# A change to a kernel

A Trainium2 kernel in raw Bass. Each change is traced through the code before it is run; then its result is given, and at the end why.

## The inputs

From the reference program:

~~~python
kernel_name = 'mk_seq_preln_d1_jaxref_r8_d2fe36'
~~~

The reference program's inputs, by name, type and shape:

~~~text
L0_attn_x: float32 [32, 256, 128]
L0_attn_norm_weight: float32 [128]
L0_attn_w_qkv: float32 [3072, 128]
L0_attn_w_out: float32 [128, 1024]
L0_attn_persist_mem: float32 [16, 4, 64]
L0_ffn_wf: float32 [128, 128]
L0_ffn_uf: float32 [128, 128]
L0_ffn_bf: float32 [128]
L0_ffn_wi: float32 [128, 128]
L0_ffn_ui: float32 [128, 128]
L0_ffn_bi: float32 [128]
L0_ffn_wc: float32 [128, 128]
L0_ffn_uc: float32 [128, 128]
L0_ffn_bc: float32 [128]
L0_ffn_wo: float32 [128, 128]
L0_ffn_uo: float32 [128, 128]
L0_ffn_bo: float32 [128]
L0_ffn_in_c: float32 [128]
~~~

## The kernel

This version passes the check below. Parts that the changes do not touch are left out, as marked.

~~~python
import concourse.bass as bass
from concourse import mybir
from contextlib import ExitStack
NB, NT, D = 32, 256, 128
NH, DH, NPM = 16, 64, 4
DI = NH * DH
P = 128
NPAIR = NH // 2
QT = NT // P
NKEY = NT + NPM
NEND = NKEY - 2 * P
Q1 = P - NPM
QE = NT - NEND
SCOL = NT + (NT - Q1)
CHUNKS = [(0, 0, 0), (1, Q1, NT)]
SW0 = P + NPM
WS = 64.0
RS = 256.0
LOWEST = -3e38
EPS_LN = 1e-5
EPS_RMS = 1.1920928955078125e-07
GATES = 3
CONSTS = [("cos", 2 * NT), ("sin", 2 * NT), ("ident", P), ("mask_q", SW0 + NKEY), ("mask_end", NH * NEND),
# ... lines 24 to 31 left out
def wait(eng, sem, count):
    if isinstance(count, int) and count <= 0:
        return
    eng.wait_ge(sem, count)
def build(nc, x, x_last, w_qkv_t, w_out_t, norm_w, pm_k, pm_v, ffn_w, ffn_b, bo_row, consts, out):
    f32, f16, bf16 = mybir.dt.float32, mybir.dt.float16, mybir.dt.bfloat16
    ALU = mybir.AluOpType
    ACT = mybir.ActivationFunctionType
    AX = mybir.AxisListType
    CS, NCONST = const_slices()
    ctx = ExitStack()
    with ctx:
        def sb(name, shape, dt):
            return ctx.enter_context(nc.sbuf_tensor(name, shape, dt))
        def sem(name):
            return ctx.enter_context(nc.semaphore(name))
        x_sb = sb("x_sb", [P, NB, QT * D], f32)
# ... lines 49 to 65 left out
        ident_f = sb("ident_f", [P, P], f32)
# ... lines 67 to 80 left out
        sh = sb("sh", [P, QT + 1, 6], f32)
        sh_mv = sb("sh_mv", [P, QT + 1, 2], f32)
# ... lines 83 to 94 left out
        qk = sb("qk", [P, NH, 2 * NKEY], f32)
        k_end = sb("k_end", [P, 2, NPAIR * NEND], f32)
        qk_h = sb("qk_h", [P, NPAIR, 2 * NKEY], f16)
        v_sb = sb("v_sb", [P, 2, DI], f32)
        v_end = sb("v_end", [NPAIR * NEND, DI], f32)
        top = sb("top", [P, QT, 2, 64], f32)
        masked = sb("masked", [P, SW0 + NKEY], bf16)
        prob = sb("prob", [P, 4, 2, SCOL], f32)
        prob_end = sb("prob_end", [NPAIR * NEND, 2, NPAIR, NEND], f32)
# ... lines 104 to 109 left out
        sx_mv = sb("sx_mv", [P, QT, 2], f32)
        sx_b = sb("sx_b", [P, QT], f32)
        sx_r = sb("sx_r", [P, QT], f32)
        xn = sb("xn", [P, QT * D], f32)
        xt_hi = sb("xt_hi", [P, NT], f16)
# ... lines 115 to 122 left out
        v_end_dram = nc.dram_tensor("v_end_scratch", [P, DI], f32, kind="Internal").ap()
        bank = [ctx.enter_context(nc.psum_tensor(f"bank{i}", [P, 512], f32)) for i in range(8)]
# ... lines 125 to 129 left out
        ps_misc = bank[7]
        S = {n: sem(n) for n in (
# ... lines 132 to 139 left out
        DVE_H, DVE_B, DVE_C, POOL_H = 1, 2, 5, 6
        SHUF = [i ^ 1 for i in range(32)]
# ... lines 142 to 146 left out
        def at3(t, b):
            return t[:, b, :] if isinstance(b, int) else t[:, bass.ds(b, 1), :].rearrange("p o n -> p (o n)")
        def at3s(t, b, lo, hi):
            return t[:, b, lo:hi] if isinstance(b, int) else t[:, bass.ds(b, 1), lo:hi].rearrange("p o n -> p (o n)")
        def iterations(eng, body):
            for j in (0, 1, 2):
                body(j, True, True, j >= 1, j >= 2)
            with eng.Fori(3, NB - 1) as j:
                body(j, True, True, True, True)
            body(NB - 1, False, True, True, True)
            body(NB, False, False, True, True)
            body(NB + 1, False, False, False, True)
        OWN = (slice(0, 64), slice(64, 128))
        block = ctx.enter_context(nc.Block())
        @block.sync
        def _(sp):
            sp.dma_start(x_end[:, :], x_last).then_inc(S["ld_end"], 16)
            for i in range(nchunk):
                sp.dma_start(x_sb[:, i * xb:(i + 1) * xb, :].rearrange("p b (q d) -> p b q d", q=QT),
                             x_d[:, i * xb:(i + 1) * xb, :, :]).then_inc(ld_x[i], 16)
            sp.dma_start(v_sb[0:NPM, 0, :], pm_v).then_inc(S["ld_pm"], 16)
            sp.dma_start(wo_sb[:, :, :], w_out_t.rearrange("(c p) d -> p c d", p=P)).then_inc(S["ld_wo"], 16)
            sp.wait_ge(S["ve_copied"], 2)
            sp.dma_start(v_end_dram, raw[:, 0:4, :].rearrange("p c n -> p (c n)")).then_inc(S["ve_stored"], 16)
            sp.wait_ge(S["ve_stored"], 16)
            def body(j, h, a, b, c):
                if not a:
                    return
                wait(sp, S["pv_ready"], NPAIR * j)
                src = v_end_dram[NEND * j:NEND * j + NEND, :] if isinstance(j, int) else v_end_dram[bass.ds(j * NEND, NEND), :]
                for s in range(NPAIR):
                    sp.dma_start(v_end[s * NEND:(s + 1) * NEND, :], src).then_inc(S["v_end"], 16)
            iterations(nc.sync, body)
            for g in range(8):
                sp.wait_ge(S["fin_out"], g + 1)
                sp.dma_start(out_d[:, 4 * g:4 * g + 4, :, :],
                             x_sb[:, 4 * g:4 * g + 4, :].rearrange("p b (q d) -> p b q d", q=QT)).then_inc(S["stored"], 16)
            sp.wait_ge(S["stored"], 16 * 8)
        @block.gpsimd
        def _(pool):
            G = nc.gpsimd
            G.memset(expo[:, :], -0.5).then_inc(S["casts_pool"], 1)
            G.memset(top[:, :, :, :], 0.0).then_inc(S["casts_pool"], 1)
            G.memset(pm_parts[:, :], 0.0).then_inc(S["casts_pool"], 1)
            G.memset(h_hi[:, 0:NPM], 0.0).then_inc(S["casts_pool"], 1)
            G.memset(h_lo[:, 0:NPM], 0.0).then_inc(S["casts_pool"], 1)
            G.memset(bo_one[:, :], WS).then_inc(S["casts_pool"], 1)
            G.memset(eps[:, :], EPS_LN).then_inc(S["casts_pool"], 1)
            G.memset(eps_rms[:, :], EPS_RMS).then_inc(S["casts_pool"], 1)
            def factors(n, count, base):
                pool.wait_ge(S["h_stats"], count)
                v = sh_mv[:, 0:n, 1]
                u, r1, r2 = (t[:, 0:n] for t in (sh_u, sh_r1, sh_r2))
                k = [base]
                def link(ins):
                    k[0] = k[0] + 1
                    ins.then_inc(S["pool_h"], 1)
                    pool.wait_ge(S["pool_h"], k[0])
                link(G.tensor_tensor(u, v, eps[:, 0:n], ALU.add))
                link(G.tensor_tensor(r1, u, expo[:, 0:n], ALU.pow))
                link(G.tensor_tensor(u, r1, r1, ALU.mult))
                link(G.tensor_tensor(u, u, v, ALU.mult))
                link(G.tensor_tensor(u, u, eps_rms[:, 0:n], ALU.add))
                link(G.tensor_tensor(r2, u, expo[:, 0:n], ALU.pow))
                G.tensor_tensor(sh_r[:, 0:n], r1, r2, ALU.mult).then_inc(S["h_rstd"], 1)
            pool.wait_ge(S["casts_pool"], 8)
            factors(QT + 1, 1, 0)
            def body(j, h, a, b, c):
                bj, cj = j - 1, j - 2
                for s in range(NPAIR):
                    if a:
                        pool.wait_ge(S["qk_read"], NPAIR * j + s + 1)
                        G.tensor_tensor(rope_b[:, s % 2, :], rope_b[:, s % 2, :], sin[:, :], ALU.mult).then_inc(S["rope_mul"], 1)
                        pool.wait_ge(S["rope_mul"], NPAIR * j + s + 1)
                        G.tensor_tensor(rope_a[:, s % 4, :], rope_a[:, s % 4, :], rope_b[:, s % 2, :],
                                        ALU.add).then_inc(S["rope_sum"], 1)
                    if b:
                        pool.wait_ge(S["exp_done"], NH * bj + 2 * s + 2)
                        G.tensor_tensor(gate_col[:, s:s + 1], expo[:, 0:1], expo[:, 0:1], ALU.mult)
                        c0 = prob[:, s % 4, :, 0:P]
                        c1 = prob[:, s % 4, :, NT:NT + P]
                        G.affine_select(out=c0, in_=c0, compare_op=ALU.is_ge, fill=0.0, base=NPM,
                                        pattern=[[0, 2], [1, P]], channel_multiplier=-1)
                        G.affine_select(out=c1, in_=c1, compare_op=ALU.is_ge, fill=0.0, base=0,
                                        pattern=[[0, 2], [1, P]], channel_multiplier=-1).then_inc(S["causal_done"], 1)
                    if h and s == 3:
                        factors(QT, j + 2, POOL_H * (j + 1))
                    if c and s == 2:
                        pool.wait_ge(S["sx_done"], cj + 1)
                        G.tensor_tensor(sx_b[:, :], sx_mv[:, :, 1], eps[:, 0:QT], ALU.add).then_inc(S["pool_b"], 1)
                        pool.wait_ge(S["pool_b"], cj + 1)
                        G.tensor_tensor(sx_r[:, :], sx_b[:, :], expo[:, 0:QT], ALU.pow).then_inc(S["sx_rstd"], 1)
            iterations(nc.gpsimd, body)
        @block.scalar
        def _(act):
            A = nc.scalar
# ... lines 243 to 249 left out
            act.wait_ge(S["ld_w"], 16)
            A.activation(w_hi[:, :], w_raw, ACT.Copy, scale=WS).then_inc(S["casts_act"], 1)
            act.wait_ge(S["ld_small"], 80)
            fr = f_raw.rearrange("p (g n) -> p g n", g=8)
            A.activation(f_hi[:, 0:4, :], fr[:, 0:4, :], ACT.Copy, scale=WS).then_inc(S["casts_act"], 1)
            A.activation(f_hi[:, 4:8, :], fr[:, 4:8, :], ACT.Copy, scale=WS / 2).then_inc(S["casts_act"], 1)
            A.activation(bias_half[:, :], bias_raw[:, 0:2], ACT.Copy, scale=0.5).then_inc(S["casts_act"], 1)
            act.wait_ge(S["ld_c"], 16)
            def const(name):
                return c_raw[:, CS[name][0]:CS[name][1]]
# ... lines 260 to 271 left out
            def h_high(count, read=0):
                act.wait_ge(S["h_tr"], count)
                wait(act, S["v_ready"], read)
                A.activation(h_hi[:, NPM:NKEY], ps_st[0][:, 0:NT], ACT.Copy, scale=nw[:, :]).then_inc(S["h_hi_done"], 1)
# ... lines 276 to 282 left out
            def hi(j, s):
                act.wait_ge(S["rope_sum"], NPAIR * j + s + 1)
                wait(act, S["sm_ready"], NH * (j - 1) + 2 * s + 2)
                A.activation(qk_h[:, s, :].rearrange("p (u n) -> p u n", u=2)[:, :, 0:NT],
                             rope_a[:, s % 4, :].rearrange("p (u n) -> p u n", u=2), ACT.Copy).then_inc(S["hi_done"], 1)
            def full(j, s):
                wait(act, S["st_ready"], NH * (j - 1) + 2 * s + 2)
                if isinstance(j, int) and j == 0 and s == 0:
                    act.wait_ge(S["casts_dve"], 5)
                for e in range(2):
                    h, own = 2 * s + e, OWN[e]
                    ins = A.activation(qk[own, h, 0:2 * (NT + NPM)].rearrange("p (u n) -> p u n", u=2)[:, :, 0:NT],
                                       rope_a[own, s % 4, :].rearrange("p (u n) -> p u n", u=2), ACT.Copy)
                ins.then_inc(S["qk_done"], 1)
            def exp(bj, h):
                s = h // 2
                act.wait_ge(S["st_ready"], NH * bj + h + 1)
                if h % 2 == 0:
                    wait(act, S["sum_ready"], 4 * bj + (s - 4) // 2 + 1)
                if h == 0:
                    wait(act, S["pv_ready"], NPAIR * bj)
                    wait(act, S["end_summed"], bj)
                    A.activation(prob_end[:, :, :, :].rearrange("p e s q -> p (e s q)"),
                                 ps_st[0][0:NPAIR * NEND, SCOL:SCOL + NH * NEND], ACT.Exp).then_inc(S["end_exp"], 1)
                A.activation(prob[:, s % 4, h % 2, :], ps_st[h % 2][:, 0:SCOL], ACT.Exp).then_inc(S["exp_done"], 1)
            def raw_copy(bj, s):
                act.wait_ge(S["pv_ready"], NPAIR * bj + s + 1)
                if s == 0:
                    wait(act, S["y_ready"], bj)
                if isinstance(bj, int) and bj == 0 and s == 0:
                    act.wait_ge(S["ve_stored"], 16)
                A.activation(raw[:, s, :], ps_pv[:, 0:NT], ACT.Copy, scale=1.0 / RS).then_inc(S["raw_done"], 1)
            def body(j, h, a, b, c):
                bj, cj = j - 1, j - 2
                for s in range(NPAIR):
                    if b:
                        exp(bj, 2 * s)
                        exp(bj, 2 * s + 1)
                    if a and s >= 1:
                        hi(j, s - 1)
                        full(j, s - 1)
                    if c and s == 3:
                        act.wait_ge(S["xt_ready"], cj + 1)
                        wait(act, S["gate_ready"], 2 * cj)
                        A.activation(xt_hi[:, :], ps_misc[:, 0:NT], ACT.Copy).then_inc(S["xt_hi_done"], 1)
                    if b and s >= 1:
                        raw_copy(bj, s - 1)
                    if c and s == 5:
                        act.wait_ge(S["gate_ready"], 2 * cj + 1)
                        wait(act, S["state_done"], cj)
                        A.activation(th[:, 0, :], ps_misc[:, 0:NT], ACT.Tanh, bias=bias_half[:, 0:1],
                                     scale=0.5 / WS)
                        A.activation(th[:, 1, :], ps_misc[:, NT:2 * NT], ACT.Tanh, bias=bias_half[:, 1:2],
                                     scale=0.5 / WS).then_inc(S["gate_read"], 1)
                        act.wait_ge(S["gate_ready"], 2 * cj + 2)
                        A.activation(th[:, 2, :], ps_proj[0][:, 0:NT], ACT.Tanh, bias=bias_raw[:, 2:3],
                                     scale=1.0 / WS)
                        A.activation(at3(pre, cj), ps_proj[0][:, NT:2 * NT], ACT.Copy).then_inc(S["gate_read"], 1)
                if a:
                    def value_copy(n):
                        act.wait_ge(S["v_ready"], 4 * j + n + 1)
                        if n == 0:
                            wait(act, S["pv_ready"], NPAIR * j)
                        A.activation(v_sb[:, n // 2, (n % 2) * 512:(n % 2) * 512 + 512], ps_proj[n % 2][:, :], ACT.Copy,
                                     scale=1.0 / WS).then_inc(S["v_done"], 1)
                    hi(j, NPAIR - 1)
                    value_copy(0)
                    value_copy(1)
                    full(j, NPAIR - 1)
                    act.wait_ge(S["qk_done"], NPAIR * j + NPAIR)
                    wait(act, S["st_ready"], NH * (j - 1) + 1)
                    for e in range(2):
                        ins = A.activation(k_end[OWN[e], e, :].rearrange("p (s n) -> p s n", s=NPAIR),
                                           qk[OWN[e], e::2, NKEY + QE:NKEY + NT], ACT.Copy)
                    ins.then_inc(S["k_end_done"], 1)
                    value_copy(2)
                    value_copy(3)
                if h:
                    h_high(j + 2, 4 * j + 4)
                if b:
                    raw_copy(bj, NPAIR - 1)
                if a:
                    act.wait_ge(S["top_tr"], j + 1)
                    for e in range(2):
                        ins = A.activation(qk[OWN[1 - e], e::2, 0:NT],
                                           ps_misc[OWN[1 - e], 0:NT].unsqueeze(1).to_broadcast([64, NPAIR, NT]), ACT.Copy)
                    ins.then_inc(S["top_copied"], 1)
            iterations(nc.scalar, body)
            act.wait_ge(S["cf_ready"], 1)
            A.copy(cf[:, :], ps_misc[:, 0:NT]).then_inc(S["cf_done"], 1)
            for g in range(8):
                act.wait_ge(S["fin_sum"], g + 1)
# ... lines 375 to 377 left out
        def _(dve):
            V = nc.vector
            chain = [0]
            def link(ins):
                chain[0] += 1
                ins.then_inc(S["dve_pro"], 1)
                dve.wait_ge(S["dve_pro"], chain[0])
            dve.wait_ge(S["casts_act"], 1)
            V.scalar_tensor_tensor(w_lo[:, :], w_raw, WS, w_hi[:, :], ALU.mult, ALU.subtract).then_inc(S["casts_dve"], 1)
            dve.wait_ge(S["casts_act"], 3)
            fr = f_raw.rearrange("p (g n) -> p g n", g=8)
            V.scalar_tensor_tensor(f_lo[:, 0:4, :], fr[:, 0:4, :], WS, f_hi[:, 0:4, :], ALU.mult,
                                   ALU.subtract).then_inc(S["casts_dve"], 1)
            V.scalar_tensor_tensor(f_lo[:, 4:8, :], fr[:, 4:8, :], WS / 2, f_hi[:, 4:8, :], ALU.mult,
                                   ALU.subtract).then_inc(S["casts_dve"], 1)
            dve.wait_ge(S["casts_pool"], 3)
            dve.wait_ge(S["casts_act"], 16)
            pk = pmk_raw[:, :].rearrange("p (c n) -> p c n", c=NPAIR)
# ... lines 396 to 413 left out
            def moments(src, mv, n):
                for q in range(n):
                    last = V.bn_aggr(mv[:, q, :], src[:, q, :])
                return last
            def normalise(q, src):
                return V.tensor_scalar(xn0[:, q * D:(q + 1) * D], src, sh_mv[:, q, 0:1], sh_r[:, q:q + 1],
                                       ALU.subtract, ALU.mult)
            def h_low(count):
                dve.wait_ge(S["h_hi_done"], count)
                V.scalar_tensor_tensor(h_lo[:, NPM:NKEY], ps_st[0][:, 0:NT], nw[:, :], h_hi[:, NPM:NKEY],
                                       ALU.mult, ALU.subtract).then_inc(S["h_lo_done"], 1)
# ... lines 425 to 436 left out
            V.scalar_tensor_tensor(h_end[:, 1, :], ps_sum[:, 0:P], nw[:, :], h_end[:, 0, :],
                                   ALU.mult, ALU.subtract).then_inc(S["end_done"], 1)
            h_low(1)
            for i in range(1, nchunk):
                dve.wait_ge(ld_x[i], 16)
            def body(j, h, a, b, c):
                bj, cj = j - 1, j - 2
                kh, kb, kc = [0], [0], [0]
                def carry_wait(column):
                    V.tensor_tensor(carry[:, column:column + 1], expo[:, 0:1], expo[:, 0:1], ALU.mult)
                def link_h(ins):
                    kh[0] += 1
                    ins.then_inc(S["dve_h"], 1)
                    dve.wait_ge(S["dve_h"], DVE_H * j + kh[0])
                def link_b(ins):
                    kb[0] += 1
                    ins.then_inc(S["dve_b"], 1)
                    dve.wait_ge(S["dve_b"], DVE_B * bj + kb[0])
                def link_c(ins):
                    kc[0] += 1
                    ins.then_inc(S["dve_c"], 1)
                    dve.wait_ge(S["dve_c"], DVE_C * cj + kc[0])
                def maxima(h):
                    dve.wait_ge(S["sm_ready"], NH * j + h + 1)
                    if h == 0:
                        wait(dve, S["top_tr"], j)
                        if isinstance(j, int) and j == 0:
                            dve.wait_ge(S["casts_pool"], 2)
                    carry_wait(h)
                    for q, c0, n in ((0, 0, SW0), (1, SW0, NKEY)):
                        ins = V.tensor_tensor_reduce(masked[:, c0:c0 + n], ps_sm[:, c0:c0 + n], mask_q[:, c0:c0 + n], 1.0,
                                                     LOWEST, ALU.add, ALU.max, top[:, q, 0, h:h + 1])
                    ins.then_inc(S["max_done"], 1)
                def divide(n):
                    dve.wait_ge(S["r_ready"], 4 * cj + n + 1)
                    if n == 0:
                        dve.wait_ge(S["raw_done"], NPAIR * cj + NPAIR)
                    r = (ps_pv, ps_sum)[n % 2]
                    o = raw[:, 2 * n:2 * n + 2, :].rearrange("p c n -> p (c n)")
                    V.tensor_tensor(o, r[:, :], o, ALU.mult).then_inc(S["norm_done"], 1)
                for s in range(NPAIR):
                    if a:
                        dve.wait_ge(S["qk_proj"], NPAIR * j + s + 1)
                        wait(dve, S["qk_done"], NPAIR * j + s - 3)
                        wait(dve, S["rope_sum"], NPAIR * j + s - 1)
                        V.tensor_tensor(rope_a[:, s % 4, :], ps_proj[s % 2][:, :], cos[:, :], ALU.mult)
                        V.stream_shuffle(rope_b[:, s % 2, :], ps_proj[s % 2][:, :], SHUF).then_inc(S["qk_read"], 1)
                        if s >= 2:
                            maxima(2 * s - 4)
                    if b and s == 0:
                        dve.wait_ge(S["end_exp"], bj + 1)
                        wait(dve, S["sum_ready"], 4 * bj)
                        V.tensor_reduce(prob_end_sum[:, :, :], prob_end[:, :, :, :].rearrange("p e s q -> p e q s"), AX.X,
                                        ALU.add).then_inc(S["end_summed"], 1)
                    if c and s <= 1:
                        divide(2 * s)
                        divide(2 * s + 1)
                    if a and s >= 2:
                        maxima(2 * s - 3)
                    if c and s == 1:
                        dve.wait_ge(S["y_ready"], cj + 1)
                        V.tensor_tensor(at3(x_sb, cj), ps_misc[:, 0:QT * D], at3(x_sb, cj), ALU.add).then_inc(S["x1_done"], 1)
                        dve.wait_ge(S["x1_done"], cj + 1)
                        carry_wait(NH)
                        V.bn_stats(sx[:, 0, :], at3s(x_sb, cj, 0, D))
                        link_c(V.bn_stats(sx[:, 1, :], at3s(x_sb, cj, D, 2 * D)))
                        carry_wait(NH + 1)
                        moments(sx, sx_mv, QT).then_inc(S["sx_done"], 1)
                    if h and s == 2:
                        dve.wait_ge(S["h_xn"], j + 1)
                        V.bn_stats(sh[:, 0, :], at3s(x_sb, j + 1, 0, D))
                        link_h(V.bn_stats(sh[:, 1, :], at3s(x_sb, j + 1, D, 2 * D)))
                        carry_wait(NH + 2)
                        moments(sh, sh_mv, QT).then_inc(S["h_stats"], 1)
                    if h and s == 5:
                        dve.wait_ge(S["h_rstd"], j + 2)
                        dve.wait_ge(S["h_tr"], j + 1)
                        for q in range(QT):
                            last = normalise(q, at3s(x_sb, j + 1, q * D, (q + 1) * D))
                        last.then_inc(S["h_xn"], 1)
                    if c and s == 2:
                        dve.wait_ge(S["sx_rstd"], cj + 1)
                        wait(dve, S["xt_ready"], cj)
                        for q in range(QT):
                            last = V.tensor_scalar(xn[:, q * D:(q + 1) * D], at3s(x_sb, cj, q * D, (q + 1) * D),
                                                   sx_mv[:, q, 0:1], sx_r[:, q:q + 1], ALU.subtract, ALU.mult)
                        last.then_inc(S["xn_ready"], 1)
                    if c and s == 4:
                        dve.wait_ge(S["xt_hi_done"], cj + 1)
                        V.tensor_tensor(xt_lo[:, :], ps_misc[:, 0:NT], xt_hi[:, :], ALU.subtract).then_inc(S["xt_lo_done"], 1)
                    if c and s == 6:
                        dve.wait_ge(S["gate_read"], 2 * cj + 2)
                        link_c(V.scalar_tensor_tensor(ga[:, :], th[:, 0, :], 1.0, c2[:, :], ALU.add, ALU.mult))
                        link_c(V.scalar_tensor_tensor(gb[:, :], th[:, 1, :], 1.0, th[:, 2, :], ALU.add, ALU.mult))
                        link_c(V.scalar_tensor_tensor(c2[:, :], ga[:, :], 0.5, gb[:, :], ALU.mult, ALU.add))
                        link_c(V.tensor_copy(c_hi[:, :], c2[:, :]))
                        V.tensor_tensor(c_lo[:, :], c2[:, :], c_hi[:, :], ALU.subtract).then_inc(S["state_done"], 1)
                if a:
                    for n in range(12, NH):
                        maxima(n)
                    dve.wait_ge(S["max_done"], NH * j + NH)
                    V.tensor_copy(top[:, :, 1, 0:NH], top[:, :, 0, 0:NH]).then_inc(S["top_done"], 1)
                if h:
                    h_low(j + 2)
                if b:
                    dve.wait_ge(S["sum_ready"], 4 * bj + 4)
                    link_b(V.reciprocal(linv[:, :], ps_sum[:, 0:NT]))
                    link_b(V.tensor_copy(linv_hi[:, :], linv[:, :]))
                    V.tensor_tensor(linv_lo[:, :], linv[:, :], linv_hi[:, :], ALU.subtract).then_inc(S["linv_done"], 1)
                assert not h or kh[0] == DVE_H
                assert not b or kb[0] == DVE_B
# ... lines 548 to 550 left out
            def fin_add(g):
                v = pre[:, 4 * g:4 * g + 4, :]
                V.tensor_tensor(v, v, cf[:, :].unsqueeze(1).to_broadcast([P, 4, QT * D]), ALU.add).then_inc(S["fin_sum"], 1)
            def fin_res(g):
                dve.wait_ge(S["fin_tanh"], g + 1)
                v = pre[:, 4 * g:4 * g + 4, :]
                o = x_sb[:, 4 * g:4 * g + 4, :]
                V.tensor_tensor(o, o, v, ALU.add).then_inc(S["fin_out"], 1)
            fin_add(0)
            for g in range(1, 8):
# ... lines 561 to 564 left out
        def _(pe):
            T = nc.tensor
            pe.wait_ge(S["casts_act"], 16)
            def transpose_x(j):
                pe.wait_ge(S["h_xn"], j + 1)
                for q in range(QT):
                    last = T.transpose(ps_st[0][:, q * P:(q + 1) * P], xn0[:, q * D:(q + 1) * D], ident_f[:, :])
                last.then_inc(S["h_tr"], 1)
# ... lines 573 to 578 left out
            SPLIT = [(0, 0), (0, 1), (1, 0)]
            H, W, FW = (h_hi, h_lo), (w_hi, w_lo), (f_hi, f_lo)
# ... lines 581 to 587 left out
            def project(j, s):
                if s == 0:
                    pe.wait_ge(S["h_lo_done"], j + 1)
                if s >= 2:
                    pe.wait_ge(S["qk_read"], NPAIR * j + s - 1)
                else:
                    wait(pe, S["v_done"], 4 * j - 1 + s)
                for u in range(2):
                    col = u * DI + s * P
                    for i, (p, q) in enumerate(SPLIT):
                        last = T.matmul(ps_proj[s % 2][:, u * NT:(u + 1) * NT], W[q][:, col:col + P],
                                        H[p][:, NPM:NKEY], start=(i == 0), stop=(i == 2))
                last.then_inc(S["qk_proj"], 1)
            def values(j, n):
                if n < 2:
                    pe.wait_ge(S["qk_read"], NPAIR * j + 7 + n)
                else:
                    pe.wait_ge(S["v_done"], 4 * j + n - 1)
                kc, col = n // 2, 2 * DI + (n % 2) * 512
                for i, (p, q) in enumerate(SPLIT):
                    last = T.matmul(ps_proj[n % 2][:, :], H[p][:, kc * P:kc * P + P], W[q][:, col:col + 512],
                                    start=(i == 0), stop=(i == 2 and kc == 1))
                if kc == 0:
                    last = T.matmul(ps_proj[n % 2][:, :], sel_pm[:, :], pm_parts[:, (n % 2) * 512:(n % 2) * 512 + 512],
                                    start=False, stop=True)
                last.then_inc(S["v_ready"], 1)
            def scores_for_max(j, h):
                s, e = h // 2, h % 2
                if e == 0:
                    pe.wait_ge(S["hi_done"], NPAIR * j + s + 1)
                wait(pe, S["max_done"], NH * j + h)
                for q, c0, n in ((0, 0, SW0), (1, SW0, NKEY)):
                    last = T.matmul(ps_sm[:, c0:c0 + n], qk_h[OWN[e], s, q * P:(q + 1) * P], qk_h[OWN[e], s, NT:NT + n],
                                    start=True, stop=True)
                last.then_inc(S["sm_ready"], 1)
            def transpose_max(j):
                pe.wait_ge(S["top_done"], j + 1)
                wait(pe, S["gate_read"], 2 * (j - 2) + 1)
                for q in range(QT):
                    last = T.transpose(ps_misc[:, q * P:(q + 1) * P], top[:, q, :, :].rearrange("p a b -> p (a b)"),
                                       ident_f[:, :])
                last.then_inc(S["top_tr"], 1)
            def scores_t(bj, h):
                s, e = h // 2, h % 2
                if h == 0:
                    pe.wait_ge(S["top_copied"], bj + 1)
                if e == 0:
                    pe.wait_ge(S["qk_done"], NPAIR * bj + s + 1)
                wait(pe, S["exp_done"], NH * bj + h - 1)
                ps = ps_st[e]
                for kc, q0, c0 in CHUNKS:
                    last = T.matmul(ps[:, c0:c0 + NT - q0], qk[:, h, NT + kc * P:NT + (kc + 1) * P], qk[:, h, q0:NT],
                                    start=True, stop=True)
                if h == 0:
                    pe.wait_ge(S["k_end_done"], bj + 1)
                    n = NPAIR * NEND
                    for e in range(2):
                        o = ps[0:n, SCOL + e * n:SCOL + (e + 1) * n]
                        T.matmul(o, k_end[:, e, :], qk[:, e::2, QE:NT], start=True, stop=False)
                        last = T.matmul(o, ident_b[:, 0:n], mask_end[:, e * n:(e + 1) * n], start=False, stop=True)
                last.then_inc(S["st_ready"], 1)
            def attend(bj, s):
                pe.wait_ge(S["causal_done"], NPAIR * bj + s + 1)
                wait(pe, S["raw_done"], NPAIR * bj + s)
                if s == 0:
                    pe.wait_ge(S["v_done"], 4 * bj + 4)
                    pe.wait_ge(S["v_end"], 16 * NPAIR * (bj + 1))
                    wait(pe, S["norm_done"], 4 * bj)
                for kc, q0, c0 in CHUNKS:
                    for e in range(2):
                        col = (2 * s + e) * DH
                        T.matmul(ps_pv[64 * e:64 * e + 64, q0:NT], v_sb[:, kc, col:col + DH],
                                 prob[:, s % 4, e, c0:c0 + NT - q0], start=(kc == 0), stop=False)
                for e in range(2):
                    col = (2 * s + e) * DH
                    last = T.matmul(ps_pv[64 * e:64 * e + 64, QE:NT], v_end[:, col:col + DH], prob_end[:, e, s, :],
                                    start=False, stop=True)
                last.then_inc(S["pv_ready"], 1)
            def sums(bj, g):
                for kc, q0, c0 in CHUNKS:
                    for r in range(4):
                        last = T.matmul(ps_sum[32 * r:32 * r + 32, q0:NT], ones_sum[:, g, :],
                                        prob[:, (2 * g + r // 2) % 4, r % 2, c0:c0 + NT - q0],
                                        start=(g == 0 and kc == 0), stop=False, skip_group_check=True)
                if g == 3:
                    pe.wait_ge(S["end_summed"], bj + 1)
                    for e in range(2):
                        last = T.matmul(ps_sum[:, QE:NT], ones_end[0:NPAIR * NEND, e, :], prob_end_sum[:, e, :],
                                        start=False, stop=(e == 1), skip_group_check=True)
                last.then_inc(S["sum_ready"], 1)
            def spread(bj, n):
                if n == 0:
                    pe.wait_ge(S["linv_done"], bj + 1)
                    pe.wait_ge(S["raw_done"], NPAIR * bj + NPAIR)
                if n >= 2:
                    pe.wait_ge(S["norm_done"], 4 * bj + n - 1)
                r = (ps_pv, ps_sum)[n % 2]
                for u in range(2):
                    T.matmul(r[:, u * NT:(u + 1) * NT], sel_pair[:, 2 * n + u, :], linv_hi[:, :], start=True, stop=False)
                    last = T.matmul(r[:, u * NT:(u + 1) * NT], sel_pair[:, 2 * n + u, :], linv_lo[:, :],
                                    start=False, stop=True)
                last.then_inc(S["r_ready"], 1)
            def project_out(bj, n, b):
                pe.wait_ge(S["norm_done"], 4 * bj + n + 1)
                if n == 0 and b:
                    pe.wait_ge(S["top_copied"], bj + 2)
                for s in (2 * n, 2 * n + 1):
                    for q in range(QT):
                        last = T.matmul(ps_misc[:, q * D:(q + 1) * D], raw[:, s, q * P:(q + 1) * P], wo_sb[:, s, :],
                                        start=(s == 0 and q == 0), stop=(s == NPAIR - 1 and q == QT - 1),
                                        skip_group_check=True)
                if n == 3:
                    last.then_inc(S["y_ready"], 1)
            def transpose_xn(cj):
                pe.wait_ge(S["xn_ready"], cj + 1)
                for q in range(QT):
                    last = T.transpose(ps_misc[:, q * P:(q + 1) * P], xn[:, q * D:(q + 1) * D], ident_f[:, :])
                last.then_inc(S["xt_ready"], 1)
            def gates(j, cj, a):
                pe.wait_ge(S["xt_lo_done"], cj + 1)
                wait(pe, S["state_done"], cj)
                X, C = (xt_hi, xt_lo), (c_hi, c_lo)
                if a:
                    pe.wait_ge(S["qk_read"], NPAIR * j + 5)
                for g in range(GATES):
                    o = (ps_misc, ps_proj[0])[g // 2][:, (g % 2) * NT:(g % 2) * NT + NT]
                    for i, (p, q) in enumerate(SPLIT):
                        T.matmul(o, FW[q][:, g, :], X[p][:, :], start=(i == 0), stop=False)
                    for i, (p, q) in enumerate(SPLIT):
                        last = T.matmul(o, FW[q][:, 4 + g, :], C[p][:, :], start=False, stop=(i == 2))
                    if g == 1:
                        last.then_inc(S["gate_ready"], 1)
                for t in range(QT):
                    for i, (p, q) in enumerate(SPLIT):
                        last = T.matmul(ps_proj[0][:, NT + t * D:NT + (t + 1) * D], X[p][:, t * P:(t + 1) * P],
                                        FW[q][:, 3, :], start=(i == 0), stop=(i == 2))
                last.then_inc(S["gate_ready"], 1)
            def body(j, h, a, b, c):
                bj, cj = j - 1, j - 2
                for s in range(NPAIR):
                    if a:
                        if c and s == 6:
                            pe.wait_ge(S["gate_read"], 2 * cj + 2)
                        project(j, s)
                        if s >= 2:
                            scores_for_max(j, 2 * s - 4)
                    if c and s == 1:
                        project_out(cj, 1, b)
                        spread(cj, 3)
# ... lines 737 to 744 left out
                    if c and s == 1:
                        project_out(cj, 2, b)
                        project_out(cj, 3, b)
                    if b and s >= 1:
                        attend(bj, s - 1)
                        if s in (2, 4, 6):
                            sums(bj, s // 2 - 1)
                    if a and s >= 2:
                        scores_for_max(j, 2 * s - 3)
                    if c and s == 3:
                        transpose_xn(cj)
                    if c and s == 5:
                        gates(j, cj, a)
                for n in range(4):
                    if a:
                        scores_for_max(j, 12 + n)
                        values(j, n)
                    if b and n == 1:
                        attend(bj, NPAIR - 1)
                if h:
                    wait(pe, S["exp_done"], NH * bj + NH - 1)
                    transpose_x(j + 1)
                if b:
                    sums(bj, 3)
                if a:
                    transpose_max(j)
            iterations(nc.tensor, body)
            pe.wait_ge(S["state_done"], NB)
            C = (c_hi, c_lo)
# ... lines 774 to 779 left out
def constants():
# ... lines 781 to 783 left out
    def put(name, a):
        c[:a.shape[0], cols[name][0]:cols[name][1]] = a
# ... lines 786 to 791 left out
    put("cos", np.concatenate([np.tile(np.cos(ang), (2, 1)) * f for f in both], axis=1))
    put("sin", np.concatenate([np.tile(np.sin(ang) * sign, (2, 1)) * f for f in both], axis=1))
# ... lines 794 to 802 left out
    put("mask_end", np.tile(np.where(own, 0.0, -1e30), (1, 2)))
# ... lines 804 to 824 left out
def kernel(**inputs):
# ... lines 826 to 847 left out
    args = [nc.dram_tensor(k, v.shape, mb.dt.from_np(v.dtype), kind="ExternalInput").ap() for k, v in arrays.items()]
    args.append(nc.dram_tensor("out", (NB, NT, D), mb.dt.float32, kind="ExternalOutput").ap())
# ... lines 850 to 853 left out
~~~

## The check

Each version is built for the chip and then run in the instruction-level simulator with its race detector on. The run must end, and the outputs must be finite and agree with the reference within bounds. A version can fail by a data race, a semaphore race, a deadlock, NaN or inf, wrong values, a read of memory that it has not written, or a refusal by the build. The simulator fills memory that was never written with NaN and refuses most reads of bytes that still belong to an earlier tile.

## Change 1, to the kernel above

~~~diff
--- before.py
+++ after.py
@@ -97,7 +97,7 @@
         qk_h = sb("qk_h", [P, NPAIR, 2 * NKEY], f16)
         v_sb = sb("v_sb", [P, 2, DI], f32)
         v_end = sb("v_end", [NPAIR * NEND, DI], f32)
-        top = sb("top", [P, QT, 2, 64], f32)
+        top = sb("top", [P, 2, QT, 2, 64], f32)
         masked = sb("masked", [P, SW0 + NKEY], bf16)
         prob = sb("prob", [P, 4, 2, SCOL], f32)
         prob_end = sb("prob_end", [NPAIR * NEND, 2, NPAIR, NEND], f32)
@@ -186,7 +186,7 @@
         def _(pool):
             G = nc.gpsimd
             G.memset(expo[:, :], -0.5).then_inc(S["casts_pool"], 1)
-            G.memset(top[:, :, :, :], 0.0).then_inc(S["casts_pool"], 1)
+            G.memset(top[:, :, :, :, :], 0.0).then_inc(S["casts_pool"], 1)
             G.memset(pm_parts[:, :], 0.0).then_inc(S["casts_pool"], 1)
             G.memset(h_hi[:, 0:NPM], 0.0).then_inc(S["casts_pool"], 1)
             G.memset(h_lo[:, 0:NPM], 0.0).then_inc(S["casts_pool"], 1)
@@ -229,7 +229,7 @@
                                         pattern=[[0, 2], [1, P]], channel_multiplier=-1)
                         G.affine_select(out=c1, in_=c1, compare_op=ALU.is_ge, fill=0.0, base=0,
                                         pattern=[[0, 2], [1, P]], channel_multiplier=-1).then_inc(S["causal_done"], 1)
-                    if h and s == 3:
+                    if h and s == 0:
                         factors(QT, j + 2, POOL_H * (j + 1))
                     if c and s == 2:
                         pool.wait_ge(S["sx_done"], cj + 1)
@@ -299,12 +299,21 @@
                 act.wait_ge(S["st_ready"], NH * bj + h + 1)
                 if h % 2 == 0:
                     wait(act, S["sum_ready"], 4 * bj + (s - 4) // 2 + 1)
-                if h == 0:
+                if h == 2:
                     wait(act, S["pv_ready"], NPAIR * bj)
                     wait(act, S["end_summed"], bj)
                     A.activation(prob_end[:, :, :, :].rearrange("p e s q -> p (e s q)"),
                                  ps_st[0][0:NPAIR * NEND, SCOL:SCOL + NH * NEND], ACT.Exp).then_inc(S["end_exp"], 1)
                 A.activation(prob[:, s % 4, h % 2, :], ps_st[h % 2][:, 0:SCOL], ACT.Exp).then_inc(S["exp_done"], 1)
+            def spread_top(j, half):
+                act.wait_ge(S["top_tr"], 2 * j + half + 1)
+                wait(act, S["st_ready"], NH * (j - 1) + NH // 2 * (half + 1))
+                for e in range(2):
+                    h0, h1 = NH // 2 * half + e, NH // 2 * (half + 1)
+                    ins = A.activation(qk[OWN[1 - e], h0:h1:2, 0:NT],
+                                       ps_misc[OWN[1 - e], half * NT:(half + 1) * NT].unsqueeze(1).to_broadcast(
+                                           [64, NPAIR // 2, NT]), ACT.Copy)
+                ins.then_inc(S["top_copied"], 1)
             def raw_copy(bj, s):
                 act.wait_ge(S["pv_ready"], NPAIR * bj + s + 1)
                 if s == 0:
@@ -318,15 +327,13 @@
                     if b:
                         exp(bj, 2 * s)
                         exp(bj, 2 * s + 1)
+                    if c and s == 4:
+                        act.wait_ge(S["xt_ready"], cj + 1)
+                        wait(act, S["gate_ready"], 2 * cj)
+                        A.activation(xt_hi[:, :], ps_misc[:, 0:NT], ACT.Copy).then_inc(S["xt_hi_done"], 1)
                     if a and s >= 1:
                         hi(j, s - 1)
                         full(j, s - 1)
-                    if c and s == 3:
-                        act.wait_ge(S["xt_ready"], cj + 1)
-                        wait(act, S["gate_ready"], 2 * cj)
-                        A.activation(xt_hi[:, :], ps_misc[:, 0:NT], ACT.Copy).then_inc(S["xt_hi_done"], 1)
-                    if b and s >= 1:
-                        raw_copy(bj, s - 1)
                     if c and s == 5:
                         act.wait_ge(S["gate_ready"], 2 * cj + 1)
                         wait(act, S["state_done"], cj)
@@ -338,6 +345,10 @@
                         A.activation(th[:, 2, :], ps_proj[0][:, 0:NT], ACT.Tanh, bias=bias_raw[:, 2:3],
                                      scale=1.0 / WS)
                         A.activation(at3(pre, cj), ps_proj[0][:, NT:2 * NT], ACT.Copy).then_inc(S["gate_read"], 1)
+                    if b and s >= 1:
+                        raw_copy(bj, s - 1)
+                    if a and s == 7:
+                        spread_top(j, 0)
                 if a:
                     def value_copy(n):
                         act.wait_ge(S["v_ready"], 4 * j + n + 1)
@@ -346,27 +357,21 @@
                         A.activation(v_sb[:, n // 2, (n % 2) * 512:(n % 2) * 512 + 512], ps_proj[n % 2][:, :], ACT.Copy,
                                      scale=1.0 / WS).then_inc(S["v_done"], 1)
                     hi(j, NPAIR - 1)
-                    value_copy(0)
-                    value_copy(1)
                     full(j, NPAIR - 1)
                     act.wait_ge(S["qk_done"], NPAIR * j + NPAIR)
-                    wait(act, S["st_ready"], NH * (j - 1) + 1)
+                    wait(act, S["st_ready"], NH * (j - 1) + 3)
                     for e in range(2):
                         ins = A.activation(k_end[OWN[e], e, :].rearrange("p (s n) -> p s n", s=NPAIR),
                                            qk[OWN[e], e::2, NKEY + QE:NKEY + NT], ACT.Copy)
                     ins.then_inc(S["k_end_done"], 1)
-                    value_copy(2)
-                    value_copy(3)
+                    for n in range(4):
+                        value_copy(n)
                 if h:
                     h_high(j + 2, 4 * j + 4)
                 if b:
                     raw_copy(bj, NPAIR - 1)
                 if a:
-                    act.wait_ge(S["top_tr"], j + 1)
-                    for e in range(2):
-                        ins = A.activation(qk[OWN[1 - e], e::2, 0:NT],
-                                           ps_misc[OWN[1 - e], 0:NT].unsqueeze(1).to_broadcast([64, NPAIR, NT]), ACT.Copy)
-                    ins.then_inc(S["top_copied"], 1)
+                    spread_top(j, 1)
             iterations(nc.scalar, body)
             act.wait_ge(S["cf_ready"], 1)
             A.copy(cf[:, :], ps_misc[:, 0:NT]).then_inc(S["cf_done"], 1)
@@ -458,15 +463,20 @@
                     dve.wait_ge(S["dve_c"], DVE_C * cj + kc[0])
                 def maxima(h):
                     dve.wait_ge(S["sm_ready"], NH * j + h + 1)
-                    if h == 0:
-                        wait(dve, S["top_tr"], j)
+                    if h in (0, NH // 2):
+                        wait(dve, S["top_tr"], 2 * (j - 1) + 1 + h // (NH // 2))
                         if isinstance(j, int) and j == 0:
                             dve.wait_ge(S["casts_pool"], 2)
                     carry_wait(h)
                     for q, c0, n in ((0, 0, SW0), (1, SW0, NKEY)):
                         ins = V.tensor_tensor_reduce(masked[:, c0:c0 + n], ps_sm[:, c0:c0 + n], mask_q[:, c0:c0 + n], 1.0,
-                                                     LOWEST, ALU.add, ALU.max, top[:, q, 0, h:h + 1])
+                                                     LOWEST, ALU.add, ALU.max, top[:, h // 8, q, 0, h:h + 1])
                     ins.then_inc(S["max_done"], 1)
+                def copy_top(half):
+                    n = NH // 2
+                    dve.wait_ge(S["max_done"], NH * j + n * (half + 1))
+                    V.tensor_copy(top[:, half, :, 1, n * half:n * half + n],
+                                  top[:, half, :, 0, n * half:n * half + n]).then_inc(S["top_done"], 1)
                 def divide(n):
                     dve.wait_ge(S["r_ready"], 4 * cj + n + 1)
                     if n == 0:
@@ -476,14 +486,14 @@
                     V.tensor_tensor(o, r[:, :], o, ALU.mult).then_inc(S["norm_done"], 1)
                 for s in range(NPAIR):
                     if a:
+                        if s >= 2:
+                            maxima(2 * s - 4)
                         dve.wait_ge(S["qk_proj"], NPAIR * j + s + 1)
                         wait(dve, S["qk_done"], NPAIR * j + s - 3)
                         wait(dve, S["rope_sum"], NPAIR * j + s - 1)
                         V.tensor_tensor(rope_a[:, s % 4, :], ps_proj[s % 2][:, :], cos[:, :], ALU.mult)
                         V.stream_shuffle(rope_b[:, s % 2, :], ps_proj[s % 2][:, :], SHUF).then_inc(S["qk_read"], 1)
-                        if s >= 2:
-                            maxima(2 * s - 4)
-                    if b and s == 0:
+                    if b and s == 2:
                         dve.wait_ge(S["end_exp"], bj + 1)
                         wait(dve, S["sum_ready"], 4 * bj)
                         V.tensor_reduce(prob_end_sum[:, :, :], prob_end[:, :, :, :].rearrange("p e s q -> p e q s"), AX.X,
@@ -493,6 +503,21 @@
                         divide(2 * s + 1)
                     if a and s >= 2:
                         maxima(2 * s - 3)
+                    if c and s == 3:
+                        dve.wait_ge(S["sx_rstd"], cj + 1)
+                        wait(dve, S["xt_ready"], cj)
+                        for q in range(QT):
+                            last = V.tensor_scalar(xn[:, q * D:(q + 1) * D], at3s(x_sb, cj, q * D, (q + 1) * D),
+                                                   sx_mv[:, q, 0:1], sx_r[:, q:q + 1], ALU.subtract, ALU.mult)
+                        last.then_inc(S["xn_ready"], 1)
+                    if a and s == 6:
+                        copy_top(0)
+                    if h and s == 0:
+                        dve.wait_ge(S["h_xn"], j + 1)
+                        V.bn_stats(sh[:, 0, :], at3s(x_sb, j + 1, 0, D))
+                        link_h(V.bn_stats(sh[:, 1, :], at3s(x_sb, j + 1, D, 2 * D)))
+                        carry_wait(NH + 2)
+                        moments(sh, sh_mv, QT).then_inc(S["h_stats"], 1)
                     if c and s == 1:
                         dve.wait_ge(S["y_ready"], cj + 1)
                         V.tensor_tensor(at3(x_sb, cj), ps_misc[:, 0:QT * D], at3(x_sb, cj), ALU.add).then_inc(S["x1_done"], 1)
@@ -502,25 +527,12 @@
                         link_c(V.bn_stats(sx[:, 1, :], at3s(x_sb, cj, D, 2 * D)))
                         carry_wait(NH + 1)
                         moments(sx, sx_mv, QT).then_inc(S["sx_done"], 1)
-                    if h and s == 2:
-                        dve.wait_ge(S["h_xn"], j + 1)
-                        V.bn_stats(sh[:, 0, :], at3s(x_sb, j + 1, 0, D))
-                        link_h(V.bn_stats(sh[:, 1, :], at3s(x_sb, j + 1, D, 2 * D)))
-                        carry_wait(NH + 2)
-                        moments(sh, sh_mv, QT).then_inc(S["h_stats"], 1)
                     if h and s == 5:
                         dve.wait_ge(S["h_rstd"], j + 2)
                         dve.wait_ge(S["h_tr"], j + 1)
                         for q in range(QT):
                             last = normalise(q, at3s(x_sb, j + 1, q * D, (q + 1) * D))
                         last.then_inc(S["h_xn"], 1)
-                    if c and s == 2:
-                        dve.wait_ge(S["sx_rstd"], cj + 1)
-                        wait(dve, S["xt_ready"], cj)
-                        for q in range(QT):
-                            last = V.tensor_scalar(xn[:, q * D:(q + 1) * D], at3s(x_sb, cj, q * D, (q + 1) * D),
-                                                   sx_mv[:, q, 0:1], sx_r[:, q:q + 1], ALU.subtract, ALU.mult)
-                        last.then_inc(S["xn_ready"], 1)
                     if c and s == 4:
                         dve.wait_ge(S["xt_hi_done"], cj + 1)
                         V.tensor_tensor(xt_lo[:, :], ps_misc[:, 0:NT], xt_hi[:, :], ALU.subtract).then_inc(S["xt_lo_done"], 1)
@@ -534,8 +546,7 @@
                 if a:
                     for n in range(12, NH):
                         maxima(n)
-                    dve.wait_ge(S["max_done"], NH * j + NH)
-                    V.tensor_copy(top[:, :, 1, 0:NH], top[:, :, 0, 0:NH]).then_inc(S["top_done"], 1)
+                    copy_top(1)
                 if h:
                     h_low(j + 2)
                 if b:
@@ -620,17 +631,22 @@
                     last = T.matmul(ps_sm[:, c0:c0 + n], qk_h[OWN[e], s, q * P:(q + 1) * P], qk_h[OWN[e], s, NT:NT + n],
                                     start=True, stop=True)
                 last.then_inc(S["sm_ready"], 1)
-            def transpose_max(j):
-                pe.wait_ge(S["top_done"], j + 1)
-                wait(pe, S["gate_read"], 2 * (j - 2) + 1)
+            def transpose_top(j, half):
+                pe.wait_ge(S["top_done"], 2 * j + half + 1)
+                if half == 0:
+                    wait(pe, S["gate_read"], 2 * (j - 2) + 1)
+                else:
+                    pe.wait_ge(S["top_copied"], 2 * j + 1)
                 for q in range(QT):
-                    last = T.transpose(ps_misc[:, q * P:(q + 1) * P], top[:, q, :, :].rearrange("p a b -> p (a b)"),
-                                       ident_f[:, :])
+                    last = T.transpose(ps_misc[:, half * NT + q * P:half * NT + (q + 1) * P],
+                                       top[:, half, q, :, :].rearrange("p a b -> p (a b)"), ident_f[:, :])
                 last.then_inc(S["top_tr"], 1)
             def scores_t(bj, h):
                 s, e = h // 2, h % 2
                 if h == 0:
-                    pe.wait_ge(S["top_copied"], bj + 1)
+                    pe.wait_ge(S["top_copied"], 2 * bj + 1)
+                if h == 2:
+                    pe.wait_ge(S["top_copied"], 2 * bj + 2)
                 if e == 0:
                     pe.wait_ge(S["qk_done"], NPAIR * bj + s + 1)
                 wait(pe, S["exp_done"], NH * bj + h - 1)
@@ -638,7 +654,7 @@
                 for kc, q0, c0 in CHUNKS:
                     last = T.matmul(ps[:, c0:c0 + NT - q0], qk[:, h, NT + kc * P:NT + (kc + 1) * P], qk[:, h, q0:NT],
                                     start=True, stop=True)
-                if h == 0:
+                if h == 2:
                     pe.wait_ge(S["k_end_done"], bj + 1)
                     n = NPAIR * NEND
                     for e in range(2):
@@ -690,7 +706,7 @@
             def project_out(bj, n, b):
                 pe.wait_ge(S["norm_done"], 4 * bj + n + 1)
                 if n == 0 and b:
-                    pe.wait_ge(S["top_copied"], bj + 2)
+                    pe.wait_ge(S["top_copied"], 2 * (bj + 2))
                 for s in (2 * n, 2 * n + 1):
                     for q in range(QT):
                         last = T.matmul(ps_misc[:, q * D:(q + 1) * D], raw[:, s, q * P:(q + 1) * P], wo_sb[:, s, :],
@@ -728,9 +744,11 @@
                     if a:
                         if c and s == 6:
                             pe.wait_ge(S["gate_read"], 2 * cj + 2)
+                        if s >= 2:
+                            scores_for_max(j, 2 * s - 4)
                         project(j, s)
                         if s >= 2:
-                            scores_for_max(j, 2 * s - 4)
+                            scores_for_max(j, 2 * s - 3)
                     if c and s == 1:
                         project_out(cj, 1, b)
                         spread(cj, 3)
@@ -745,21 +763,21 @@
                     if c and s == 1:
                         project_out(cj, 2, b)
                         project_out(cj, 3, b)
+                    if c and s == 5:
+                        gates(j, cj, a)
                     if b and s >= 1:
                         attend(bj, s - 1)
                         if s in (2, 4, 6):
                             sums(bj, s // 2 - 1)
-                    if a and s >= 2:
-                        scores_for_max(j, 2 * s - 3)
                     if c and s == 3:
                         transpose_xn(cj)
-                    if c and s == 5:
-                        gates(j, cj, a)
+                    if a and s == 6:
+                        transpose_top(j, 0)
                 for n in range(4):
                     if a:
                         scores_for_max(j, 12 + n)
                         values(j, n)
-                    if b and n == 1:
+                    if b and n == 0:
                         attend(bj, NPAIR - 1)
                 if h:
                     wait(pe, S["exp_done"], NH * bj + NH - 1)
@@ -767,7 +785,7 @@
                 if b:
                     sums(bj, 3)
                 if a:
-                    transpose_max(j)
+                    transpose_top(j, 1)
             iterations(nc.tensor, body)
             pe.wait_ge(S["state_done"], NB)
             C = (c_hi, c_lo)
~~~

### Trace

1. Hunks in diff order.
- `top` becomes [P, 2, QT, 2, 64] f32, 2 KiB per partition instead of 1 KiB; its memset follows.
- Pool: `factors` (h) moves from s == 3 to s == 0.
- ACT: the `prob_end` exp moves from h == 2's predecessor h == 0 to h == 2. `spread_top(j, half)` is new (qk, ps_misc, top_tr, st_ready, top_copied). `xt_hi` goes to s == 4, `raw_copy` after the gate reads, `spread_top(j, 0)` to s == 7. `value_copy` goes after `k_end`, whose wait becomes st_ready +3.
- DVE: `maxima` uses `top[:, h // 8, ...]`, with top_tr waits at h 0 and 8. `copy_top(half)` is new. The first `maxima` of a trip precedes rope, the `prob_end` reduce goes to s == 2, xn to s == 3, h stats to s == 0.
- PE: `transpose_top(j, half)` replaces `transpose_max`. `scores_t` waits top_copied 2bj+1 at h 0 and 2bj+2 at h 2, with the end matmuls at h == 2. `project_out` waits 2(bj+2). `scores_for_max` moves around `project`, `gates` before `attend`, `attend(7)` to n == 0.

2. Operands of the new `top`. Transposing `top[:, half, q]` takes a contiguous 128 columns, so partition a*64+h holds head h's maximum. Half 0 fills columns 0..7 and half 1 fills 8..15; the rest stay 0 from the Pool memset, which DVE awaits through casts_pool. `spread_top` copies half 0 to heads 0..7 and half 1 to heads 8..15, each reading its own row h. The memset and copy are whole-range or simple strided operands. SBUF grows by 1 KiB per partition; the total cannot be formed here.

3. top_tr and top reuse. Two increments per trip, 2j after trip j-1. `maxima(0)` waits 2j-1 (half 0 of j-1 transposed) and `maxima(8)` waits 2j (half 1). j=0 gives -1 and 0, which are skipped; j=1 gives 1 and 2. Each half is overwritten only after its own transpose: closed.

4. Bank 7. Half 0 writes ps_misc 0:256 at PE s == 6. Is ACT's gate read finished? `wait(pe, S["gate_read"], 2 * (j - 2) + 1)` follows the two th reads of trip j, and the gates at s == 5 come earlier on PE. Half 1 waits `top_copied` 2j+1, so ACT has left the bank. On the next trip `scores_t(bj, 2)` waits 2bj+2, and `project_out(cj, 0)` waits 2(cj+2) = 2j, which is both spreads of trip j-1. Closed.

5. qk overwritten under the end matmuls? They now run in `scores_t(bj, 2)` and read `qk[:, e::2, QE:NT]` of all heads, while `full(j, 0)` waits only st_ready 16(j-1)+2. On ACT, though, `full(j, 0)` sits at s == 1 after `exp(bj, 3)`, which waited 16bj+4 with bj = j-1. The end matmuls' increment is number 16bj+3, so they are complete. `spread_top(j, 0)` waits +8, and `k_end` waits +3. Closed. Their inputs need all of qk and k_end: top_copied 2bj+2 and k_end_done bj+1 cover them.

6. Cycles in the new order. At s == 6 DVE runs `maxima(8)`, rope, `maxima(9)`, `copy_top(0)`; PE has already queued both scores before `transpose_top(j, 0)`. ACT's `spread_top(j, 0)` at s == 7 needs top_tr 2j+1 and st_ready +8, neither of which needs ACT's later work. `hi(j, 7)` comes after it, and `scores_for_max(14)` waits for that. `values(2)` waits v_done 4j+1, and `value_copy(0)` waits pv_ready 8j. That comes from `attend(bj, 7)`, now at n == 0 ahead of `values(2)`: no cycle. xn at s == 3, xt_hi and xt_lo at s == 4 and gates at s == 5 run in chain order.

7. Moved statistics. `factors` at Pool s == 0 follows DVE's h stats at s == 0, gated by h_stats j+2. `normalise` at s == 5 waits h_rstd j+2, and the stats wait h_xn j+1 before sh_mv is rewritten. sx_r is produced at Pool s == 2 and consumed at DVE s == 3. No gap.

8. prob_end writer and readers. Writer: ACT at `if h == 2:`, after st_ready 16bj+3, incrementing end_exp. It precedes `exp(bj, 2)` on ACT, so only exp_done 16bj+3 or end_exp bj+1 covers it. Reader one: the DVE reduce, moved to s == 2, waits end_exp. Reader two is `attend(bj, s)`: `prob_end[:, e, s, :]`.

9. What does `attend(bj, 0)` wait for? Take j=1, bj=0: causal_done 1; raw_done 0 (skipped); v_done 4; v_end 128; norm_done 0 (skipped). Pool raises causal_done 1 after `exp_done` 0+2 = 2, meaning heads 0 and 1 only. ACT issues the prob_end exp after head 1's exp and before head 2's. So causal_done 1 does not include it; before the change the exp preceded head 0 and was included.

10. Does another PE wait before `attend(0, 0)` at s == 1 cover it? `scores_t(2)` waits exp_done 1 and `scores_t(3)` waits 2. `project(1, 1)` waits v_done 4 from trip 0. `sums` with end_summed comes only at g == 3, at the end of the trip. On a trip with c, norm_done comes from `divide` on DVE s 0 and 1, ahead of the reduce that waits end_exp. None reaches exp_done 3. The `scores_t` calls stand in left-out lines of PE `body`; only a call for head 4 before `attend(0)` would wait exp_done 3. The printed pacing (exp of 2s and 2s+1 at trip s, `attend` of s-1) points to heads 2s and 2s+1 there.

11. Nature of the failure. ACT writes prob_end and PE reads its s = 0 columns with no semaphore between them, from bj=0 onward and on every trip. The Trainium skill's overview says engines run in parallel and are ordered only through semaphores. Timing would usually let the exp land first, since Pool's two selects come between, so values may look right, yet the accesses stay unordered. `attend(bj, 1)` waits causal_done 2, hence exp_done 4, and is covered; only s = 0 is exposed.

12. WAR side: the exp waits pv_ready 8bj and end_summed bj, so the old prob_end readers are done. ps_st[0] columns 388:452 are read before `exp_done` 16bj+3, which `scores_t(4)` awaits. Closed.

13. Weighing: the halves of `top`, bank 7 and the slot order hold. The one fault is `attend(bj, 0)` reading prob_end unordered with the moved exp, which the race detector should meet first at j = 1. A stale or NaN read would be secondary to it. The forecast is a data race; the remaining doubt is the left-out `scores_t` placement.

Verdict before the run: it fails with a data race (chance of passing: 14 in 100).

### Result

The version failed with a data race.

~~~text
RaceCondition: Single-core race (core 0)
READ(prob_end) without proper synchronization with prior op WRITE(prob_end) which is Activation instruction #65, but this READ is only synchronized with Activation instructions through #64.
Prior Instruction I-716 : ACT Activation wait:S[st_ready]>=3 out=[dt.float32@prob_end_set:[[64, 32], [1, 64]]] in=[dt.float32@bank2_set+388:[[512, 32], [1, 64]], 0, 1, 0] func=ActivationFunctionType.Exp  update:S[end_exp]++1
Current Instruction I-2707 :  PE Matmult out=[dt.float32@bank5_set+252:[[512, 64], [1, 4]]] in=[dt.float32@prob_end_set:[[64, 32], [1, 4]], dt.float32@v_end_set:[[1024, 32], [1, 64]]] start_tensor_calc=False stop_tensor_calc=True tile_size=(32, 64) tile_position=(0, 0) 
~~~

## Trying a fix

Steps 8 to 11 found this fault. Activation #65, I-716, is the moved `prob_end` exp (`st_ready` >= 3, `end_exp`); PE I-2707 is an `attend` end matmul synchronized only through #64. A wait for `end_exp` at `bj + 1` in `attend` at `s == 0` covers all pairs.

~~~diff
--- before.py
+++ after.py
@@ -669,4 +669,5 @@
                     pe.wait_ge(S["v_done"], 4 * bj + 4)
                     pe.wait_ge(S["v_end"], 16 * NPAIR * (bj + 1))
+                    pe.wait_ge(S["end_exp"], bj + 1)
                     wait(pe, S["norm_done"], 4 * bj)
                 for kc, q0, c0 in CHUNKS:
~~~

One `end_exp` increment comes per trip, so `bj + 1` orders the exp before every `attend` of that trip. The exp needs only `st_ready` 16bj+3, the previous trip's `pv_ready` and `end_summed`, and nothing from `attend(bj, 0)`. The new risk is a deadlock if the left-out lines place `scores_t(bj, 2)` after `attend(bj, 0)`; the printed pacing makes that unlikely. The halves of `top` and bank 7 appear closed, though a hidden second race remains possible. Chance of passing: 87 in 100.

The patched version passed the check.

The run confirms that the added wait closes the race and that nothing deadlocks; the patched version was not run on a chip. The patch cures the fault. The forecast's "needs only" is false: `exp(bj, 2)` first waits `sum_ready` 4bj - 1. Its deadlock doubt was a guess at left-out lines. `attend(bj, 0)` gives up starting before the exp; the wait could stand before its `v_end` matmuls.

## Why change 1 failed

In the passing kernel `if h == 0:` put the `prob_end` exp before head 0's exp on ACT, so the `causal_done` wait in `attend` covered it without naming it. The change moved the writer and left the reader's wait alone.

The rule comes from the message, and the Trainium skill's architecture overview agrees: unsynchronised access to one memory is a real hazard. A chip could multiply stale or unwritten `prob_end`; how often is not run.

The trace in hindsight. Step 9 decided it, taking `causal_done` 1 back to `exp_done` 2. Step 2 is false in "each reading its own row h": `spread_top` broadcasts all 64 rows of `ps_misc[OWN[1 - e], ...]` to every second head of the half. Step 8 is false in "only exp_done 16bj+3 or end_exp bj+1 covers it": `end_summed` bj+1 would too, since DVE waits `end_exp` first. Neither touches the finding. Step 10 rested on the left-out `scores_t` calls; the message settles that nothing there covered the read on the first trip. Step 11's "on every trip" is not run past it.

To carry over. When a write moves later on an in-order engine, recount each reader's waits: an increment that used to follow the write, and so covered it silently, may now precede it.
